# A change to a kernel

A Trainium2 kernel in Tile for eight cores. Each change is traced through the code before it is run; then its result is given, and at the end why.

## The inputs

From the reference program:

~~~python
kernel_name = 'mk_flamingo_gated_d1_seqx_r4_88210a'
~~~

The reference program's inputs, by name, type and shape, before any split over the cores:

~~~text
x: bfloat16 [4, 512, 512]
ctx_1024: bfloat16 [4, 512, 256]
g_xattn: bfloat16 [1]
g_ffn: bfloat16 [1]
L0_xattn_in_proj_w: bfloat16 [512, 256]
L0_xattn_conv_w: bfloat16 [512, 4]
L0_xattn_conv_b: bfloat16 [512]
L0_xattn_x_proj_w: bfloat16 [48, 512]
L0_xattn_dt_proj_w: bfloat16 [512, 16]
L0_xattn_dt_proj_b: bfloat16 [512]
L0_xattn_A_log: bfloat16 [512, 16]
L0_xattn_D: bfloat16 [512]
L0_ffn_gate_w: bfloat16 [8, 512]
L0_ffn_wd: bfloat16 [8, 128, 512]
L0_ffn_bd: bfloat16 [8, 128]
L0_ffn_wu: bfloat16 [8, 512, 128]
L0_ffn_bu: bfloat16 [8, 512]
L0_ffn_ws_d: bfloat16 [128, 512]
L0_ffn_bs_d: bfloat16 [128]
L0_ffn_ws_u: bfloat16 [512, 128]
L0_ffn_bs_u: bfloat16 [512]
~~~

## The kernel

This version passes the check below. Lines that stand in the diff are not repeated here, as marked.

~~~python
import concourse.bass as bass
from concourse import mybir
from concourse.masks import make_identity
from concourse.libnrt import (
    PhysicalAddress,
    get_dma_mask_from_physical,
    logical_to_physical_core_id,
    TRN2_NUM_CORES_PER_NODE as NODE,
)
from concourse.kernels.custom_comms.operand import DstId, remote_transfer
AF = mybir.ActivationFunctionType
ALU = mybir.AluOpType
f32 = mybir.dt.float32
bf = mybir.dt.bfloat16
POOL = mybir.EngineType.Pool
P = 128
L = 512
NS = 16
TC = 256
NCH = L // TC
NB = TC // P
GRP = 4
def input_shard_spec():
# ... lines 24 to 29 stand in the diff
    es = [e for e in range(16) if free >> e & 1][:want]
    assert len(es) == want
    return sum(1 << e for e in es)
def kernel(tc, ins, outs):
    nc = tc.nc
    out = outs[0]
    x, ctx = ins["x"], ins["ctx_1024"]
    V, S, G, T = nc.vector, nc.scalar, nc.gpsimd, nc.tensor
    groups = [list(range(8))]
    pid = nc.sync.partition_id()
# ... lines 40 to 122 stand in the diff
            in0=ident[:].unsqueeze(1).to_broadcast([P, 2, P]),
# ... lines 124 to 150 stand in the diff
            mv = wk.tile([P, 2], f32, name="mv", tag=tagn + "m")
            V.bn_aggr(out=mv[:], in_=st[:])
            ve = wk.tile([P, 1], f32, name="ve", tag=tagn + "e")
            V.tensor_scalar(out=ve[:], in0=mv[:, 1:2], scalar1=1e-5, scalar2=None, op0=ALU.add)
            rs = wk.tile([P, 1], f32, name="rs", tag=tagn + "r")
# ... lines 156 to 285 stand in the diff
            if True:
                for arm in tc.SwitchCoreId([POOL], n=4 * NODE):
                    me = arm.logical % 8
                    first = arm.logical - me
                    base = me - me % 2
                    tr, taken = [], 0
                    for j in range(2):
                        ph = logical_to_physical_core_id(first + base + j, arm.node_id_4, trn_type="TRN2")
                        pa = PhysicalAddress.from_phys(ph)
                        m = _engines(arm.pa.phys, ph, 8, taken)
                        taken |= m
                        tr.append(
                            remote_transfer(
                                dst_ids=[DstId(rid=pa.rid, pnc=pa.pnc)],
                                dma_engine_mask=m,
                                remote_sem=sem.sem,
                                src=yg[:, j, :],
                                dst=rx[:, (me % 2) * 256 : (me % 2 + 1) * 256],
                            )
                        )
# ... lines 306 to 360 stand in the diff
        def gather(c, fo):
            R, sem = Rs[c], cc.sems[NCH + c]
            if True:
                for arm in tc.SwitchCoreId([POOL], n=4 * NODE):
                    me = arm.logical % 8
                    first = arm.logical - me
                    ph = logical_to_physical_core_id(first, arm.node_id_4, trn_type="TRN2")
                    pa = PhysicalAddress.from_phys(ph)
                    cc.remote_dma_fused(
                        [
                            remote_transfer(
                                dst_ids=[DstId(rid=pa.rid, pnc=pa.pnc)],
                                dma_engine_mask=_engines(arm.pa.phys, ph, 8),
                                remote_sem=sem.sem,
                                src=fo[:],
                                dst=R[:, me, :],
                            )
                        ]
# ... lines 379 to 403 stand in the diff
~~~

## The check

Each version is built for the chip and then run in the instruction-level simulator with its race detector on. The run must end, and the outputs must be finite and agree with the reference within bounds. A version can fail by a data race, a semaphore race, a deadlock, NaN or inf, wrong values, a read of memory that it has not written, or a refusal by the build. The simulator fills memory that was never written with NaN and refuses most reads of bytes that still belong to an earlier tile. Tile gives a tile its slot at its first write; tiles of one tag take their slots in the order in which the code first writes them, while other ready work may be reordered; a deadlock over slots is found when the kernel is built.

## Change 1, to the kernel above

~~~diff
--- before.py
+++ after.py
@@ -24,6 +24,10 @@
     return {
         "x": (("core_a", "core_b"), None, None),
         "ctx_1024": (("core_a", "core_b"), None, None),
+        "L0_xattn_dt_proj_w": ("hbm", None),
+        "L0_xattn_dt_proj_b": ("hbm",),
+        "L0_xattn_A_log": ("hbm", None),
+        "L0_xattn_D": ("hbm",),
     }
 def _engines(src, dst, want, taken=0):
     free = get_dma_mask_from_physical(src, dst) & ~taken
@@ -40,83 +44,102 @@
     par = pid % 2
     own = par * 256
     oth = 256 - own
+    pidall = pid
+    pids = nc.scalar.partition_id()
+    pars = pids % 2
+    owns = pars * 256
+    oths = 256 - owns
     from contextlib import ExitStack
     with ExitStack() as es:
         cst = es.enter_context(tc.sbuf_pool(name="cst", bufs=1))
         wk = es.enter_context(tc.sbuf_pool(name="wk", bufs=2))
-        hp = es.enter_context(tc.sbuf_pool(name="hp", bufs=16))
-        atp = es.enter_context(tc.sbuf_pool(name="atp", bufs=24))
+        hp = es.enter_context(tc.sbuf_pool(name="hp", bufs=12))
+        atp = es.enter_context(tc.sbuf_pool(name="atp", bufs=32))
         hcp = es.enter_context(tc.sbuf_pool(name="hcp", bufs=4))
         psB = es.enter_context(tc.psum_pool(name="psB", bufs=3))
-        psY = es.enter_context(tc.psum_pool(name="psY", bufs=1))
-        psF = es.enter_context(tc.psum_pool(name="psF", bufs=4))
+        psY = es.enter_context(tc.psum_pool(name="psY", bufs=2))
+        psF = es.enter_context(tc.psum_pool(name="psF", bufs=3))
         def ftile(shape, dtype=f32):
             return psF.tile(shape, dtype, name="f", tag="f")
+        def btile(shape, dtype=f32):
+            return psB.tile(shape, dtype, name="pb", tag="pb")
+        wz = cst.tile([P, 512], bf, name="wz")
+        V.memset(wz[:], 0.0)
+        ident = cst.tile([P, P], bf, name="ident")
+        make_identity(nc, ident[:])
+        identf = cst.tile([P, P], f32, name="identf")
+        G.tensor_copy(out=identf[:], in_=ident[:])
+        mhalf = cst.tile([P, 1], f32, name="mhalf")
+        G.memset(mhalf[:], -0.5)
+        ebase = cst.tile([P, 2, NS], f32, name="ebase")
+        G.memset(ebase[:], 2.718281828459045)
+        onesf = cst.tile([P, P], f32, name="onesf")
+        G.memset(onesf[:], 1.0)
+        W = ins["L0_xattn_in_proj_w"]
+        CW = ins["L0_xattn_conv_w"]
+        CB = ins["L0_xattn_conv_b"]
+        XP = ins["L0_xattn_x_proj_w"]
         ctxT = cst.tile([P, 2, L], bf, name="ctxT")
         nc.sync.dma_start_transpose(out=ctxT[:], in_=ctx[0])
-        WT = cst.tile([P, 2, 512], bf, name="WT")
-        W = ins["L0_xattn_in_proj_w"]
-        nc.sync.dma_start_transpose(out=WT[:, :, 0:256], in_=W[bass.ds(own, 256), :])
-        nc.sync.dma_start_transpose(out=WT[:, :, 256:512], in_=W[bass.ds(oth, 256), :])
-        cw = cst.tile([P, 4, 4], bf, name="cw")
-        cb = cst.tile([P, 4], bf, name="cb")
-        CW = ins["L0_xattn_conv_w"]
-        CB = ins["L0_xattn_conv_b"]
+        WTs = []
         for i, o in enumerate((own, oth)):
-            nc.sync.dma_start(out=cw[:, 2 * i : 2 * i + 2, :], in_=CW[bass.ds(o, 256), :].rearrange("(a p) k -> p a k", p=P))
-            nc.sync.dma_start(out=cb[:, 2 * i : 2 * i + 2], in_=CB[bass.ds(o, 256)].rearrange("(a p) -> p a", p=P))
-        xpT = cst.tile([P, 4, 48], bf, name="xpT")
-        XP = ins["L0_xattn_x_proj_w"]
-        nc.sync.dma_start_transpose(out=xpT[:, 0:2, :], in_=XP[:, bass.ds(own, 256)])
-        nc.sync.dma_start_transpose(out=xpT[:, 2:4, :], in_=XP[:, bass.ds(oth, 256)])
+            w_ = cst.tile([P, 2, 256], bf, name=f"WT{i}")
+            nc.sync.dma_start_transpose(out=w_[:], in_=W[bass.ds(o, 256), :])
+            WTs.append(w_)
+        xp = cst.tile([48, 2, 256], bf, name="xp")
+        cws, cbs = [], []
+        for i, o in enumerate((owns, oths)):
+            cw = cst.tile([P, 2, 4], bf, name=f"cw{i}")
+            nc.scalar.dma_start(out=cw[:], in_=CW[bass.ds(o, 256), :].rearrange("(a p) k -> p a k", p=P))
+            cws.append(cw)
+        dtw = cst.tile([P, 2, 16], bf, name="dtw")
+        nc.scalar.dma_start(out=dtw[:], in_=ins["L0_xattn_dt_proj_w"][:].rearrange("(a p) r -> p a r", p=P))
+        for i, o in enumerate((owns, oths)):
+            nc.scalar.dma_start(out=xp[:, i, :], in_=XP[:, bass.ds(o, 256)])
+        for i, o in enumerate((owns, oths)):
+            cb = cst.tile([P, 2], bf, name=f"cb{i}")
+            nc.scalar.dma_start(out=cb[:], in_=CB[bass.ds(o, 256)].rearrange("(a p) -> p a", p=P))
+            cbs.append(cb)
+        gts = cst.tile([P, 2], bf, name="gts")
+        alog = cst.tile([P, 2, NS], bf, name="alog")
+        nc.gpsimd.dma_start(out=alog[:], in_=ins["L0_xattn_A_log"][:].rearrange("(a p) n -> p a n", p=P))
+        dtb = cst.tile([P, 2], bf, name="dtb")
+        nc.gpsimd.dma_start(out=dtb[:], in_=ins["L0_xattn_dt_proj_b"][:].rearrange("(a p) -> p a", p=P))
+        nc.gpsimd.dma_start(out=gts[:, 0:1], in_=ins["g_xattn"][:].unsqueeze(0).to_broadcast([P, 1]))
+        nc.gpsimd.dma_start(out=gts[:, 1:2], in_=ins["g_ffn"][:].unsqueeze(0).to_broadcast([P, 1]))
+        dsk = cst.tile([P, 2], bf, name="dsk")
+        nc.gpsimd.dma_start(out=dsk[:], in_=ins["L0_xattn_D"][:].rearrange("(a p) -> p a", p=P))
         xz = cst.tile([P, 2, 512], bf, name="xz")
-        nc.sync.dma_start(out=xz[:], in_=x[0, bass.ds(own, 256), :].rearrange("(a p) l -> p a l", p=P))
-        dtw = cst.tile([P, 2, 16], bf, name="dtw")
-        nc.sync.dma_start(out=dtw[:], in_=ins["L0_xattn_dt_proj_w"][bass.ds(own, 256), :].rearrange("(a p) r -> p a r", p=P))
-        dtb = cst.tile([P, 2], bf, name="dtb")
-        nc.sync.dma_start(out=dtb[:], in_=ins["L0_xattn_dt_proj_b"][bass.ds(own, 256)].rearrange("(a p) -> p a", p=P))
-        alog = cst.tile([P, 2, NS], bf, name="alog")
-        nc.sync.dma_start(out=alog[:], in_=ins["L0_xattn_A_log"][bass.ds(own, 256), :].rearrange("(a p) n -> p a n", p=P))
-        dsk = cst.tile([P, 2], bf, name="dsk")
-        nc.sync.dma_start(out=dsk[:], in_=ins["L0_xattn_D"][bass.ds(own, 256)].rearrange("(a p) -> p a", p=P))
-        gts = cst.tile([P, 2], bf, name="gts")
-        nc.scalar.dma_start(out=gts[:, 0:1], in_=ins["g_xattn"][:].unsqueeze(0).to_broadcast([P, 1]))
-        nc.scalar.dma_start(out=gts[:, 1:2], in_=ins["g_ffn"][:].unsqueeze(0).to_broadcast([P, 1]))
+        nc.scalar.dma_start(out=xz[:], in_=x[0, bass.ds(owns, 256), :].rearrange("(a p) l -> p a l", p=P))
         wdT = cst.tile([P, 4, 1152], bf, name="wdT")
+        wuT = cst.tile([P, 1, 4608], bf, name="wuT")
         nc.sync.dma_start_transpose(out=wdT[:, :, 0:1024], in_=ins["L0_ffn_wd"][:].rearrange("e b d -> (e b) d"))
         nc.sync.dma_start_transpose(out=wdT[:, :, 1024:1152], in_=ins["L0_ffn_ws_d"][:])
-        wuT = cst.tile([P, 1, 4608], bf, name="wuT")
-        nc.sync.dma_start_transpose(out=wuT[:, :, 0:4096], in_=ins["L0_ffn_wu"][:].rearrange("e d b -> (e d) b"))
-        nc.sync.dma_start_transpose(out=wuT[:, :, 4096:4608], in_=ins["L0_ffn_ws_u"][:])
-        gw = cst.tile([8, 512], bf, name="gw")
-        nc.scalar.dma_start(out=gw[:], in_=ins["L0_ffn_gate_w"][:])
-        bdr = cst.tile([1, 1152], bf, name="bdr")
-        nc.scalar.dma_start(out=bdr[:, 0:1024], in_=ins["L0_ffn_bd"][:].rearrange("e b -> (e b)").unsqueeze(0))
-        nc.scalar.dma_start(out=bdr[:, 1024:1152], in_=ins["L0_ffn_bs_d"][:].unsqueeze(0))
-        bu9 = cst.tile([9, 512], bf, name="bu9")
-        nc.scalar.dma_start(out=bu9[0:8, :], in_=ins["L0_ffn_bu"][:])
-        nc.scalar.dma_start(out=bu9[8:9, :], in_=ins["L0_ffn_bs_u"][:].unsqueeze(0))
-        xr = cst.tile([P, NCH, 512], bf, name="xr")
-        nc.sync.dma_start(
-            out=xr[:],
-            in_=x[0].rearrange("(c h t) d -> h t c d", c=NCH, h=2)[bass.ds(par, 1)].squeeze(0),
-        )
-        ident = cst.tile([P, P], bf, name="ident")
-        make_identity(nc, ident[:])
-        ones1 = cst.tile([1, P], bf, name="ones1")
-        G.memset(ones1[:], 1.0)
-        sel = cst.tile([9, 8, P], bf, name="sel")
-        G.tensor_copy(out=sel[:], in_=ident[0:9, 0:8].unsqueeze(2).to_broadcast([9, 8, P]))
-        mhalf = cst.tile([P, 1], f32, name="mhalf")
-        G.memset(mhalf[:], -0.5)
-        cdiag = cst.tile([P, 4, 4, P], bf, name="cdiag")
+        warm = psY.tile([P, 512], f32, name="py")
+        def warmup(k):
+            for _ in range(k):
+                T.matmul(warm[:], wz[:, 0:P], wz[:], start=True, stop=True)
+        warmup(14)
+        cdg = []
         for a in range(4):
-            G.tensor_tensor(
-                out=cdiag[:, a],
+            cd_ = cst.tile([P, 4, P], bf, name=f"cdg{a}")
+            eng = V if a < 2 else G
+            eng.tensor_tensor(
+                out=cd_[:],
                 in0=ident[:].unsqueeze(1).to_broadcast([P, 4, P]),
-                in1=cw[:, a, :].unsqueeze(2).to_broadcast([P, 4, P]),
+                in1=cws[a // 2][:, a % 2, :].unsqueeze(2).to_broadcast([P, 4, P]),
                 op=ALU.mult,
             )
+            cdg.append(cd_)
+        cbf = cst.tile([P, 4], f32, name="cbf")
+        for i in range(2):
+            V.tensor_copy(out=cbf[:, 2 * i : 2 * i + 2], in_=cbs[i][:])
+        dtbf = cst.tile([P, 2], f32, name="dtbf")
+        G.tensor_copy(out=dtbf[:], in_=dtb[:])
+        nA = cst.tile([P, 2, NS], f32, name="nA")
+        G.tensor_tensor(out=nA[:], in0=ebase[:], in1=alog[:], op=ALU.pow)
+        G.tensor_scalar(out=nA[:], in0=nA[:], scalar1=-1.0, scalar2=None, op0=ALU.mult)
+        tg = cst.tile([P, 2], f32, name="tg")
         ddiag = cst.tile([P, 2, P], bf, name="ddiag")
         G.tensor_tensor(
             out=ddiag[:],
@@ -124,27 +147,22 @@
             in1=dsk[:].unsqueeze(2).to_broadcast([P, 2, P]),
             op=ALU.mult,
         )
-        cbf = cst.tile([P, 4], f32, name="cbf")
-        V.tensor_copy(out=cbf[:], in_=cb[:])
-        dtbf = cst.tile([P, 2], f32, name="dtbf")
-        V.tensor_copy(out=dtbf[:], in_=dtb[:])
-        tg = cst.tile([P, 2], f32, name="tg")
-        S.activation(out=tg[:], in_=gts[:], func=AF.Tanh)
-        xs = cst.tile([P, 4, 4 + L], bf, name="xs")
-        G.memset(xs[:, :, 0:4], 0.0)
-        u = cst.tile([P, 4, L], bf, name="u")
+        dtwT = cst.tile([16, 256], bf, name="dtwT")
+        pw = ftile([16, 256], bf)
+        for a in range(2):
+            T.transpose(pw[:, a * P : (a + 1) * P], dtw[:, a, :], ident[:])
+        V.tensor_copy(out=dtwT[:], in_=pw[:])
+        xpT = cst.tile([P, 4, 48], bf, name="xpT")
+        px = ftile([P, 4, 48], bf)
         for a in range(4):
-            pp = ftile([P, L])
-            for k in range(2):
-                T.matmul(pp[:], WT[:, k, a * P : (a + 1) * P], ctxT[:, k, :], start=(k == 0), stop=(k == 1))
-            V.tensor_copy(out=xs[:, a, 4:], in_=pp[:])
-        for a in range(4):
-            pc = ftile([P, L])
-            for k in range(4):
-                T.matmul(pc[:], cdiag[:, a, k, :], xs[:, a, 1 + k : 1 + k + L], start=(k == 0), stop=(k == 3))
-            S.activation(out=u[:, a, :], in_=pc[:], func=AF.Silu, bias=cbf[:, a : a + 1])
-        sz = cst.tile([P, 2, 512], bf, name="sz")
-        szT = cst.tile([P, 4, 256], bf, name="szT")
+            T.transpose(px[:, a, :], xp[:, a // 2, (a % 2) * P : (a % 2 + 1) * P], ident[0:48, 0:48])
+        V.tensor_copy(out=xpT[:], in_=px[:])
+        WdT = cst.tile([P, 4, 256], bf, name="WdT")
+        for i in range(2):
+            pv = ftile([P, 2, 256])
+            for a in range(2):
+                T.matmul(pv[:, a, :], xp[0:16, i, a * P : (a + 1) * P], dtwT[:], start=True, stop=True)
+            S.copy(out=WdT[:, 2 * i : 2 * i + 2, :], in_=pv[:])
         def ln_stats(src, tagn):
             st = wk.tile([P, 6], f32, name="st", tag=tagn + "s")
             V.bn_stats(out=st[:], in_=src)
@@ -156,130 +174,187 @@
             G.tensor_tensor(out=rs[:], in0=ve[:], in1=mhalf[:], op=ALU.pow)
             nb = wk.tile([P, 1], f32, name="nb", tag=tagn + "n")
             V.scalar_tensor_tensor(out=nb[:], in0=mv[:, 0:1], scalar=-1.0, in1=rs[:], op0=ALU.mult, op1=ALU.mult)
-            return rs, nb
+            return rs, nb, mv
+        xs = []
+        for a in range(4):
+            xs_ = cst.tile([P, 4 + L], bf, name=f"xs{a}")
+            G.memset(xs_[:, 0:4], 0.0)
+            xs.append(xs_)
+        u = [cst.tile([P, L], bf, name=f"u{a}") for a in range(4)]
+        S.activation(out=tg[:], in_=gts[:], func=AF.Tanh)
+        def in_proj(a):
+            pp = ftile([P, L])
+            for k in range(2):
+                T.matmul(pp[:], WTs[a // 2][:, k, (a % 2) * P : (a % 2 + 1) * P], ctxT[:, k, :], start=(k == 0), stop=(k == 1))
+            V.tensor_copy(out=xs[a][:, 4:], in_=pp[:])
+        def conv(a):
+            pc = ftile([P, L])
+            for k in range(4):
+                T.matmul(pc[:], cdg[a][:, k, :], xs[a][:, 1 + k : 1 + k + L], start=(k == 0), stop=(k == 3))
+            S.activation(out=u[a][:], in_=pc[:], func=AF.Silu, bias=cbf[:, a : a + 1])
+        pd = [btile([P, L]) for _ in range(2)]
+        pC = btile([16, L])
+        def proj(k):
+            for a in range(2):
+                T.matmul(pd[a][:], WdT[:, k, a * P : (a + 1) * P], u[k][:], start=(k == 0), stop=(k == 3))
+            T.matmul(pC[:], xpT[:, k, 32:48], u[k][:], start=(k == 0), stop=(k == 3))
+        in_proj(0)
+        in_proj(1)
+        conv(0)
+        in_proj(2)
+        conv(1)
+        proj(0)
+        in_proj(3)
+        conv(2)
+        proj(1)
+        conv(3)
+        proj(2)
+        sz = cst.tile([P, 2, 512], bf, name="sz")
         for a in range(2):
-            rs, nb = ln_stats(xz[:, a, :], "z")
+            rs, nb, _ = ln_stats(xz[:, a, :], "z")
             S.activation(out=sz[:, a, :], in_=xz[:, a, :], func=AF.Silu, scale=rs[:, 0:1], bias=nb[:, 0:1])
-        dtwT = cst.tile([16, 256], bf, name="dtwT")
-        pw = ftile([16, 256], bf)
+        proj(3)
+        delta = [cst.tile([P, L], f32, name=f"delta{a}") for a in range(2)]
+        du = [cst.tile([P, L], bf, name=f"du{a}") for a in range(2)]
+        duT = [cst.tile([P, L // P, P], bf, name=f"duT{a}") for a in range(2)]
         for a in range(2):
-            T.transpose(pw[:, a * P : (a + 1) * P], dtw[:, a, :], ident[:])
-        V.tensor_copy(out=dtwT[:], in_=pw[:])
-        gwT = cst.tile([P, 4, 8], bf, name="gwT")
-        pg = ftile([P, 4, 8], bf)
-        for k in range(4):
-            T.transpose(pg[:, k, :], gw[:, k * P : (k + 1) * P], ident[0:8, 0:8])
-        V.tensor_copy(out=gwT[:], in_=pg[:])
-        nA = cst.tile([P, 2, NS], f32, name="nA")
-        aexp = cst.tile([P, 2, NS], f32, name="aexp")
-        delta = cst.tile([P, 2, L], f32, name="delta")
-        du = cst.tile([P, 2, L], bf, name="du")
-        duT = cst.tile([P, L // P, 256], bf, name="duT")
-        dgB = cst.tile([P, L // P, NS, P], bf, name="dgB")
-        Cb = cst.tile([P, NCH, NS, TC], bf, name="Cb")
-        S.activation(out=aexp[:], in_=alog[:], func=AF.Exp)
-        V.tensor_scalar(out=nA[:], in0=aexp[:], scalar1=-1.0, scalar2=None, op0=ALU.mult)
-        def front(c):
-            t0 = c * TC
-            ts = slice(t0, t0 + TC)
-            pd = ftile([48, TC])
-            for k in range(4):
-                T.matmul(pd[:], xpT[:, k, :], u[:, k, ts], start=(k == 0), stop=(k == 3))
-            dtl = wk.tile([16, TC], bf, name="dtl")
-            V.tensor_copy(out=dtl[:], in_=pd[0:16, :])
-            cs = wk.tile([48, TC], bf, name="cs")
-            V.tensor_copy(out=cs[32:48, :], in_=pd[32:48, :])
-            cd = nc.dram_tensor(f"cd{c}", [NS, TC], bf, kind="Internal")
-            nc.sync.dma_start(out=cd[:], in_=cs[32:48, :])
-            nc.sync.dma_start(out=Cb[:, c], in_=cd[:].unsqueeze(0).to_broadcast([P, NS, TC]))
-            dl = wk.tile([P, 2, TC], f32, name="dl")
-            for a in range(2):
-                pt = ftile([P, TC])
-                T.matmul(pt[:], dtwT[:, a * P : (a + 1) * P], dtl[:], start=True, stop=True)
-                ab = wk.tile([P, TC], f32, name="ab")
-                S.activation(out=ab[:], in_=pt[:], func=AF.Abs, bias=dtbf[:, a : a + 1])
-                S.activation(out=ab[:], in_=ab[:], func=AF.Exp, scale=-1.0)
-                S.activation(out=ab[:], in_=ab[:], func=AF.Ln, bias=1.0)
-                V.tensor_scalar(out=dl[:, a, :], in0=pt[:], scalar1=dtbf[:, a : a + 1], scalar2=0.0, op0=ALU.add, op1=ALU.max)
-                V.tensor_tensor(out=delta[:, a, ts], in0=dl[:, a, :], in1=ab[:], op=ALU.add)
-                V.tensor_tensor(out=du[:, a, ts], in0=delta[:, a, ts], in1=u[:, a, ts], op=ALU.mult)
-            for j in range(NB):
-                tb = c * NB + j
-                tsl = slice(tb * P, (tb + 1) * P)
-                pb = ftile([P, NS])
-                for k in range(4):
-                    T.matmul(pb[:], u[:, k, tsl], xpT[:, k, 16:32], start=(k == 0), stop=(k == 3))
-                bt = wk.tile([P, NS, 2], bf, name="bt")
-                V.tensor_copy(out=bt[:], in_=pb[:].unsqueeze(2).to_broadcast([P, NS, 2]))
-                V.tensor_tensor(
-                    out=dgB[:, tb].rearrange("p n (q r) -> p n q r", r=2),
-                    in0=ident[:].rearrange("p (q r) -> p q r", r=2).unsqueeze(1).to_broadcast([P, NS, 64, 2]),
-                    in1=bt[:].unsqueeze(2).to_broadcast([P, NS, 64, 2]),
-                    op=ALU.mult,
-                )
-                pq = ftile([P, 256], bf)
+            S.activation(out=delta[a][:], in_=pd[a][:], func=AF.Softplus, bias=dtbf[:, a : a + 1])
+        cs = cst.tile([16, L], bf, name="cs")
+        V.tensor_copy(out=cs[:], in_=pC[:])
+        cd = nc.dram_tensor("cd", [NS, L], bf, kind="Internal")
+        nc.sync.dma_start(out=cd[:], in_=cs[:])
+        Cb = [[cst.tile([P, GRP, TC], bf, name=f"Cb{c}{g}") for g in range(NS // GRP)] for c in range(NCH)]
+        def cload(c, g):
+            nc.sync.dma_start(
+                out=Cb[c][g][:],
+                in_=cd[g * GRP : (g + 1) * GRP, c * TC : (c + 1) * TC].unsqueeze(0).to_broadcast([P, GRP, TC]),
+            )
+        for g in range(NS // GRP):
+            cload(0, g)
+        bt = cst.tile([P, L // P, NS, 2], bf, name="bt")
+        pB = ftile([P, L // P, NS])
+        for tb in range(L // P):
+            for k in range(4):
+                T.matmul(pB[:, tb, :], u[k][:, tb * P : (tb + 1) * P], xpT[:, k, 16:32], start=(k == 0), stop=(k == 3))
+        V.tensor_copy(out=bt[:], in_=pB[:].unsqueeze(3).to_broadcast([P, L // P, NS, 2]))
+        dgB = [[cst.tile([P, GRP, P], bf, name=f"dgB{tb}{g}") for g in range(NS // GRP)] for tb in range(L // P)]
+        def mk_dgB(tb, g):
+            V.tensor_tensor(
+                out=dgB[tb][g][:].rearrange("p n (q r) -> p n q r", r=2),
+                in0=ident[:].rearrange("p (q r) -> p q r", r=2).unsqueeze(1).to_broadcast([P, GRP, 64, 2]),
+                in1=bt[:, tb, g * GRP : (g + 1) * GRP].unsqueeze(2).to_broadcast([P, GRP, 64, 2]),
+                op=ALU.mult,
+            )
+        for j in range(NB):
+            mk_dgB(j, 0)
+        for a in range(2):
+            V.tensor_tensor(out=du[a][:], in0=delta[a][:], in1=u[a][:], op=ALU.mult)
+            pq = ftile([P, L // P, P], bf)
+            for tb in range(L // P):
+                T.transpose(pq[:, tb, :], du[a][:, tb * P : (tb + 1) * P], ident[:])
+            (V.tensor_copy if a == 0 else S.copy)(out=duT[a][:], in_=pq[:])
+        nc.sync.dma_start_transpose(out=wuT[:, :, 0:4096], in_=ins["L0_ffn_wu"][:].rearrange("e d b -> (e d) b"))
+        nc.sync.dma_start_transpose(out=wuT[:, :, 4096:4608], in_=ins["L0_ffn_ws_u"][:])
+        for g in range(NS // GRP):
+            cload(1, g)
+        xr = cst.tile([P, NCH, 512], bf, name="xr")
+        nc.sync.dma_start(
+            out=xr[:],
+            in_=x[0].rearrange("(c h t) d -> h t c d", c=NCH, h=2)[bass.ds(par, 1)].squeeze(0),
+        )
+        gw = cst.tile([8, 512], bf, name="gw")
+        nc.gpsimd.dma_start(out=gw[:], in_=ins["L0_ffn_gate_w"][:])
+        bd9 = cst.tile([9, P], bf, name="bd9")
+        nc.gpsimd.dma_start(out=bd9[0:8, :], in_=ins["L0_ffn_bd"][:])
+        nc.gpsimd.dma_start(out=bd9[8:9, :], in_=ins["L0_ffn_bs_d"][:].unsqueeze(0))
+        bu9 = cst.tile([9, 512], bf, name="bu9")
+        nc.gpsimd.dma_start(out=bu9[0:8, :], in_=ins["L0_ffn_bu"][:])
+        nc.gpsimd.dma_start(out=bu9[8:9, :], in_=ins["L0_ffn_bs_u"][:].unsqueeze(0))
+        sel = cst.tile([9, 9, P], bf, name="sel")
+        G.tensor_copy(out=sel[:], in_=ident[0:9, 0:9].unsqueeze(2).to_broadcast([9, 9, P]))
+        szT = cst.tile([P, 4, 256], bf, name="szT")
+        gwT = cst.tile([P, 4, 8], f32, name="gwT")
+        S8 = cst.tile([P, 8], f32, name="S8")
+        def late_setup():
+            for tb in range(4):
+                pz = ftile([P, 256], bf)
                 for a in range(2):
-                    T.transpose(pq[:, a * P : (a + 1) * P], du[:, a, tsl], ident[:])
-                S.copy(out=duT[:, tb, :], in_=pq[:])
+                    T.transpose(pz[:, a * P : (a + 1) * P], sz[:, a, tb * P : (tb + 1) * P], ident[:])
+                S.activation(out=szT[:, tb, :], in_=pz[:], func=AF.Copy, scale=tg[:, 0:1])
+            pg = ftile([P, 4, 8], bf)
+            for k in range(4):
+                T.transpose(pg[:, k, :], gw[:, k * P : (k + 1) * P], ident[0:8, 0:8])
+            S.copy(out=gwT[:], in_=pg[:])
+            ps8 = ftile([P, 8])
+            for k in range(4):
+                T.matmul(ps8[:], onesf[:], gwT[:, k, :], start=(k == 0), stop=(k == 3))
+            S.copy(out=S8[:], in_=ps8[:])
         hprev = [[None] * (NS // GRP) for _ in range(2)]
-        yps = {}
-        def ssm(c):
-            t0 = c * TC
-            ts = slice(t0, t0 + TC)
+        pys = {}
+        def ssm_start(c):
             py = psY.tile([P, NB, 256], f32, name="py")
+            pys[c] = py
             for a in range(2):
                 for j in range(NB):
                     tb = c * NB + j
                     T.matmul(
                         py[:, j, a * P : (a + 1) * P],
-                        u[:, a, tb * P : (tb + 1) * P],
+                        u[a][:, tb * P : (tb + 1) * P],
                         ddiag[:, a, :],
                         start=(a == 0 and j == 0),
                         stop=False,
                     )
-                for g in range(NS // GRP):
-                    h = hp.tile([P, GRP, TC], bf, name="h")
-                    for q in range(GRP // 2):
-                        n0 = g * GRP + 2 * q
-                        pb = psB.tile([P, 2, TC], f32, name="pb")
-                        for j in range(NB):
-                            tb = c * NB + j
-                            T.matmul(
-                                pb[:, :, j * P : (j + 1) * P],
-                                duT[:, tb, a * P : (a + 1) * P],
-                                dgB[:, tb, n0 : n0 + 2, :],
-                                start=True,
-                                stop=True,
-                            )
-                        for i in range(2):
-                            n = n0 + i
-                            at = atp.tile([P, TC], f32, name="at")
-                            S.activation(out=at[:], in_=delta[:, a, ts], func=AF.Exp, scale=nA[:, a, n : n + 1])
-                            init = 0.0 if c == 0 else hprev[a][g][:, 2 * q + i, TC - 1 : TC]
-                            V.tensor_tensor_scan(
-                                out=h[:, 2 * q + i, :],
-                                data0=at[:],
-                                data1=pb[:, i, :],
-                                initial=init,
-                                op0=ALU.mult,
-                                op1=ALU.add,
-                            )
-                    hc = hcp.tile([P, GRP, TC], bf, name="hc")
-                    G.tensor_tensor(out=hc[:], in0=h[:], in1=Cb[:, c, g * GRP : (g + 1) * GRP, :], op=ALU.mult)
-                    for i in range(GRP):
-                        last = a == 1 and g == NS // GRP - 1 and i == GRP - 1
-                        for j in range(NB):
-                            T.matmul(
-                                py[:, j, a * P : (a + 1) * P],
-                                hc[:, i, j * P : (j + 1) * P],
-                                ident[:],
-                                start=False,
-                                stop=(last and j == NB - 1),
-                            )
-                    hprev[a][g] = h
+        def ssm(c, a, g):
+            py = pys[c]
+            ts = slice(c * TC, (c + 1) * TC)
+            fin = a == 1 and g == NS // GRP - 1
+            h = hp.tile([P, GRP, TC], bf, name="h")
+            hc = hcp.tile([P, GRP, TC], bf, name="hc")
+            def reduce(i0, n):
+                for i in range(i0, i0 + n):
+                    for j in range(NB):
+                        T.matmul(
+                            py[:, j, a * P : (a + 1) * P],
+                            hc[:, i, j * P : (j + 1) * P],
+                            ident[:],
+                            start=False,
+                            stop=(fin and i == GRP - 1 and j == NB - 1),
+                        )
+            for q in range(GRP // 2):
+                n0 = 2 * q
+                pb = btile([P, 2, TC])
+                for j in range(NB):
+                    tb = c * NB + j
+                    T.matmul(
+                        pb[:, :, j * P : (j + 1) * P],
+                        duT[a][:, tb, :],
+                        dgB[tb][g][:, n0 : n0 + 2, :],
+                        start=True,
+                        stop=True,
+                    )
+                for i in range(n0, n0 + 2):
+                    n = g * GRP + i
+                    at = atp.tile([P, TC], f32, name="at")
+                    S.activation(out=at[:], in_=delta[a][:, ts], func=AF.Exp, scale=nA[:, a, n : n + 1])
+                    init = 0.0 if c == 0 else hprev[a][g][:, i, TC - 1 : TC]
+                    V.tensor_tensor_scan(
+                        out=h[:, i, :],
+                        data0=at[:],
+                        data1=pb[:, i - n0, :],
+                        initial=init,
+                        op0=ALU.mult,
+                        op1=ALU.add,
+                    )
+                    if fin:
+                        V.tensor_tensor(out=hc[:, i, :], in0=h[:, i, :], in1=Cb[c][g][:, i, :], op=ALU.mult)
+                        reduce(i, 1)
+            if not fin:
+                G.tensor_tensor(out=hc[:], in0=h[:], in1=Cb[c][g][:], op=ALU.mult)
+                reduce(0, GRP)
+            hprev[a][g] = h
+        def gate_y(c):
             yg = wk.tile([P, NB, 256], bf, name="yg")
-            for j in range(NB):
-                V.tensor_tensor(out=yg[:, j, :], in0=py[:, j, :], in1=szT[:, c * NB + j, :], op=ALU.mult)
+            V.tensor_tensor(out=yg[:], in0=pys[c][:], in1=szT[:, c * NB : (c + 1) * NB, :], op=ALU.mult)
             return yg
         def exchange(c, yg):
             rx, sem = rxs[c], cc.sems[c]
@@ -306,55 +381,84 @@
                     cc.remote_dma_fused(tr)
                 cc.wait_inc(sem, 16, acquire=[rx[:]])
             return rx
-        def ffn(c, rx):
+        def ffn(c, rx, alloc, early):
             x2 = wk.tile([P, 512], f32, name="x2")
             V.tensor_tensor(out=x2[:], in0=xr[:, c, :], in1=rx[:], op=ALU.add)
-            rs, nb = ln_stats(x2[:], "f")
+            phs = {}
+            def bias(grp):
+                n = 4 if grp < 2 else 1
+                ph = alloc([P, n, P])
+                T.matmul(ph[:], bd9[:], sel[:, grp * 4 : grp * 4 + n, :], start=True, stop=False)
+                phs[grp] = ph
+            if early:
+                for grp in range(3):
+                    bias(grp)
+            rs, nb, mv = ln_stats(x2[:], "f")
             xn = wk.tile([P, 512], bf, name="xn")
-            S.activation(out=xn[:], in_=x2[:], func=AF.Identity, scale=rs[:, 0:1], bias=nb[:, 0:1])
+            S.activation(out=xn[:, 0:256], in_=x2[:, 0:256], func=AF.Identity, scale=rs[:, 0:1], bias=nb[:, 0:1])
+            V.tensor_scalar(out=xn[:, 256:512], in0=x2[:, 256:512], scalar1=rs[:, 0:1], scalar2=nb[:, 0:1], op0=ALU.mult, op1=ALU.add)
+            pf = ftile([P, 4, P])
+            for k in range(4):
+                T.transpose(pf[:, k, :], x2[:, k * P : (k + 1) * P], identf[:])
+            x2T = wk.tile([P, 4, P], f32, name="x2T")
+            S.copy(out=x2T[:], in_=pf[:])
             pT = ftile([P, 4, P], bf)
             for k in range(4):
                 T.transpose(pT[:, k, :], xn[:, k * P : (k + 1) * P], ident[:])
             xnT = wk.tile([P, 4, P], bf, name="xnT")
             V.tensor_copy(out=xnT[:], in_=pT[:])
+            def down(grp):
+                if not early:
+                    bias(grp)
+                ph = phs[grp]
+                for i, e in enumerate(range(grp * 4, min(grp * 4 + 4, 9))):
+                    for k in range(4):
+                        T.matmul(ph[:, i, :], wdT[:, k, e * P : (e + 1) * P], xnT[:, k, :], start=False, stop=(k == 3 and e in (3, 7, 8)))
+            down(0)
             plg = ftile([P, 8])
             for k in range(4):
-                T.matmul(plg[:], xnT[:, k, :], gwT[:, k, :], start=(k == 0), stop=(k == 3))
+                T.matmul(plg[:], x2T[:, k, :], gwT[:, k, :], start=(k == 0), stop=(k == 3))
+            down(1)
+            nm = wk.tile([P, 1], f32, name="nm")
+            V.tensor_scalar(out=nm[:], in0=mv[:, 0:1], scalar1=-1.0, scalar2=None, op0=ALU.mult)
+            lg = wk.tile([P, 8], f32, name="lg")
+            V.scalar_tensor_tensor(out=lg[:], in0=S8[:], scalar=nm[:, 0:1], in1=plg[:], op0=ALU.mult, op1=ALU.add)
             m8 = wk.tile([P, 8], f32, name="m8")
-            V.max(out=m8[:], in_=plg[:])
+            V.max(out=m8[:], in_=lg[:])
             hb = wk.tile([P, 1], f32, name="hb")
             V.tensor_scalar(out=hb[:], in0=m8[:, 0:1], scalar1=m8[:, 1:2], scalar2=-0.5, op0=ALU.add, op1=ALU.mult)
+            lc = wk.tile([P, 8], f32, name="lc")
+            V.tensor_scalar(out=lc[:], in0=lg[:], scalar1=hb[:, 0:1], scalar2=rs[:, 0:1], op0=ALU.add, op1=ALU.mult)
             tnh = wk.tile([P, 8], f32, name="tnh")
-            S.activation(out=tnh[:], in_=plg[:], func=AF.Tanh, bias=hb[:, 0:1])
+            S.activation(out=tnh[:], in_=lc[:], func=AF.Tanh)
             V.tensor_scalar(out=tnh[:], in0=tnh[:], scalar1=1.0, scalar2=0.5, op0=ALU.add, op1=ALU.mult)
             cmb = wk.tile([P, 9], bf, name="cmb")
             G.memset(cmb[:, 8:9], 1.0)
-            V.scalar_tensor_tensor(out=cmb[:, 0:8], in0=plg[:], scalar=m8[:, 1:2], in1=tnh[:], op0=ALU.is_ge, op1=ALU.mult)
+            V.scalar_tensor_tensor(out=cmb[:, 0:8], in0=lg[:], scalar=m8[:, 1:2], in1=tnh[:], op0=ALU.is_ge, op1=ALU.mult)
+            ges = []
+            for grp in (0, 1):
+                ge = wk.tile([P, 4, P], bf, name=f"ge{grp}")
+                S.activation(out=ge[:], in_=phs[grp][:], func=AF.Gelu)
+                ges.append(ge)
+            down(2)
             pcT = ftile([9, P], bf)
             T.transpose(pcT[:], cmb[:], ident[:])
             cT = wk.tile([9, P], bf, name="cT")
             V.tensor_copy(out=cT[:], in_=pcT[:])
-            hT = wk.tile([P, 9, P], bf, name="hT")
-            for grp in range(3):
-                es_ = range(grp * 4, min(grp * 4 + 4, 9))
-                ph = ftile([P, 4, P])
-                for i, e in enumerate(es_):
-                    for k in range(4):
-                        T.matmul(ph[:, i, :], wdT[:, k, e * P : (e + 1) * P], xnT[:, k, :], start=(k == 0), stop=False)
-                    T.matmul(ph[:, i, :], bdr[:, e * P : (e + 1) * P], ones1[:], start=False, stop=True)
-                ge = wk.tile([P, 4, P], bf, name="ge")
-                if grp < 2:
-                    S.activation(out=ge[:], in_=ph[:], func=AF.Gelu)
-                    pbc = ftile([P, 4, P])
-                    for i, e in enumerate(es_):
-                        T.matmul(pbc[:, i, :], sel[:, e, :], cT[:], start=True, stop=True)
-                    V.tensor_tensor(out=hT[:, grp * 4 : grp * 4 + 4, :], in0=ge[:], in1=pbc[:], op=ALU.mult)
-                else:
-                    S.activation(out=hT[:, 8, :], in_=ph[:, 0, :], func=AF.Gelu)
+            hT = [wk.tile([P, 4 if grp < 2 else 1, P], bf, name=f"hT{grp}") for grp in range(3)]
+            pbcs = []
+            for grp in range(2):
+                pbc = ftile([P, 4, P])
+                for i in range(4):
+                    T.matmul(pbc[:, i, :], sel[:, grp * 4 + i, :], cT[:], start=True, stop=True)
+                pbcs.append(pbc)
+            for grp in (0, 1):
+                V.tensor_tensor(out=hT[grp][:], in0=ges[grp][:], in1=pbcs[grp][:], op=ALU.mult)
+            S.activation(out=hT[2][:], in_=phs[2][:], func=AF.Gelu)
             po = ftile([P, 512])
             T.matmul(po[:], cT[:], bu9[:], start=True, stop=False)
-            for e in range(9):
-                T.matmul(po[:], hT[:, e, :], wuT[:, 0, e * 512 : (e + 1) * 512], start=False, stop=(e == 8))
+            for e in (8, 0, 1, 2, 3, 4, 5, 6, 7):
+                T.matmul(po[:], hT[e // 4][:, e % 4, :], wuT[:, 0, e * 512 : (e + 1) * 512], start=False, stop=(e == 7))
             fo = wk.tile([P, 512], bf, name="fo")
             V.scalar_tensor_tensor(out=fo[:], in0=po[:], scalar=tg[:, 1:2], in1=x2[:], op0=ALU.mult, op1=ALU.add)
             return fo
@@ -379,25 +483,41 @@
                     )
                     if me == 0:
                         cc.wait_inc(sem, 64, acquire=[R[:]])
-            with tc.If(pid == 0):
+            with tc.If(pidall == 0):
                 ov = out.rearrange("b (c h t) d -> c h t b d", c=NCH, h=2)
                 rv = R[:].rearrange("p (b h) d -> h p b d", h=2)
                 for hh in range(2):
                     nc.sync.dma_start(out=ov[c, hh], in_=rv[hh])
-        for c in range(NCH):
-            front(c)
-        for tb in range(4):
-            pz = ftile([P, 256], bf)
-            for a in range(2):
-                T.transpose(pz[:, a * P : (a + 1) * P], sz[:, a, tb * P : (tb + 1) * P], ident[:])
-            V.tensor_scalar(out=szT[:, tb, :], in0=pz[:], scalar1=tg[:, 0:1], scalar2=None, op0=ALU.mult)
         rxs = [cst.tile([P, 512], bf, name=f"rx{c}") for c in range(NCH)]
         Rs = [cst.tile([P, 8, 512], bf, name=f"R{c}") for c in range(NCH)]
         cc = es.enter_context(
             tc.collective(replica_groups=groups, shared_outs=[t[:] for t in rxs + Rs], sems=2 * NCH)
         )
-        for c in range(NCH):
-            yg = ssm(c)
-            rx = exchange(c, yg)
-            fo = ffn(c, rx)
-            gather(c, fo)
+        NG = NS // GRP
+        order = [(a, g) for a in range(2) for g in range(NG)]
+        ssm_start(0)
+        for a, g in order:
+            ssm(0, a, g)
+            if a == 0 and g + 1 < NG:
+                for j in range(NB):
+                    mk_dgB(j, g + 1)
+            if a == 0 and g == 1:
+                late_setup()
+            if a == 1:
+                for j in range(NB):
+                    mk_dgB(NB + j, g)
+        yg = gate_y(0)
+        ssm_start(1)
+        ssm(1, 0, 0)
+        rx = exchange(0, yg)
+        ssm(1, 0, 1)
+        ssm(1, 0, 2)
+        ssm(1, 0, 3)
+        fo0 = ffn(0, rx, ftile, False)
+        for g in range(NG):
+            ssm(1, 1, g)
+        yg = gate_y(1)
+        rx = exchange(1, yg)
+        gather(0, fo0)
+        fo1 = ffn(1, rx, btile, True)
+        gather(1, fo1)
~~~

### Trace

1. The diff, in order.
 - Shard spec: dt_proj weight and bias, A_log and D gain an "hbm" axis.
 - Scalar-queue registers `owns`/`oths`; pools become hp 12, atp 32, psB 3, psY 2, psF 3.
 - Constants `wz`, `identf`, `ebase`, `onesf`; loads split into per-half tiles over the sync, scalar and gpsimd queues.
 - `warm` matmuls, `cdg`, `nA` by pow, `WdT`, per-block `xs`/`u`; `proj` into `pd`, `pC`; Softplus.
 - `ssm` per (c, a, g); a vector path for the last group; `gate_y`.
 - `ffn` gets `alloc`/`early`, fp32 logits, bias through `sel`.
 - New top-level order, with `gather(0)` after `exchange(1)`.

2. Shards. `dtw` reads `[:].rearrange("(a p) r -> p a r", p=P)` into [128, 2, 16], so 256 local rows are needed; formerly `bass.ds(own, 256)` took them from 512. Does "hbm" select the same half? x is split over core_a and core_b only, and `rv` reads "(b h)" with h the low bit of `me`. The remaining two-way axis is the pair member, which agrees with `par = pid % 2`. The mesh definition is not printed, but the shapes agree.

3. PSUM banks: 3 + 2 + 3 = 8. `warm` has name "py", [P, 512] f32, 2 KiB. First writes under that name are warm, py0, py1: slot 0, slot 1, then slot 0 after the fourteenth warm-up matmul. Nothing reads `warm`. The count depends on the name serving as tag, as it does for the existing tiles.

4. SBUF bytes per partition. cst: constants to `onesf` 2464; ctxT, WT and xp 5120, giving 7584; small loads about 350; xz 2048; wdT and wuT 18432; cdg 4096; nA, tg, biases and ddiag about 740; dtwT, xpT, WdT 2944; xs 4128; u 4096; sz 2048; delta 4096; du and duT 4096; cs 1024; Cb 8 x 2048 = 16384; bt 256; dgB 16384; xr 2048; gw, bd9, bu9, sel 4608; szT 2048; gwT and S8 160; rx and R 18432. The sum is about 116000. wk holds about 13350 a set, twice 26700. hp 24576, hcp 8192, atp 32768. The total is about 208236. The Trainium skill's SBUF page leaves about 208 KiB, 212992, after the descriptor scratch. It fits by about 4.7 KB with 32-byte rounding; coarser rounding would consume that, so a small doubt remains.

5. Projection. `WdT[m, d]` is the sum over r of xp[r, m] * dtwT[r, d], K = 16 at partitions 0..15. `proj(k)` accumulates in `pd[0]`, `pd[1]`, `pC`, three separate pb banks, start at k = 0 and stop at k = 3. Are open groups mixed in one bank? No: each of the three is 512 f32 wide, which fills a bank alone. Both u and xp use own-then-other order. The pb slots free after the two Softplus reads and the `cs` copy, before `btile` in `ssm` needs them; none of those readers depends on ssm.

6. Shared-bank starts: `pv[:, a, :]` and `pB[:, tb, :]` run complete groups one after another. A later start clears bits, not data, as the Trainium skill's PSUM page says, so finished columns stay. `px` transposes step 48 bf16 elements, 96 bytes, an even run on a 4-byte boundary.

7. Softplus replaces max(x, 0) + ln(1 + exp(-|x|)), the same function. Is it a legal function? The Trainium skill's list of functions is open-ended and does not settle it. `nA` = -(e ** alog): pow on GpSimd with SBUF operands; `rs` already uses pow there. No new GpSimd operand is PSUM: the `cdg`, `sel`, `identf` and `hc` inputs are all SBUF.

8. dgB trips. Before the loop j = 0, 1 make group 0 of blocks 0 and 1. `ssm(0,0,0)` uses them; groups 1..3 follow after g = 0, 1, 2. During a = 1, `mk_dgB(NB + j, g)` makes blocks 2, 3 for g = 0..3, before `ssm(1, 0, 0)`. `Cb[0]` and `Cb[1]` are both loaded. `late_setup` at a = 0, g = 1 writes szT before `gate_y(0)`; sz, tg and gw were written above it.

9. h slots: chunk 0 takes 0..7, `ssm(1,0,0..3)` takes 8..11, and `ssm(1,1,0)` needs h0. Its last reader is `ssm(1,0,0)`, earlier in order, so it frees. Later trips free h1..h3 similarly. `reduce` sees hc written: in the last group V writes `hc[:, i, :]` and then `reduce(i, 1)`; otherwise G writes all four. The closing stop falls at i = 3, j = 1.

10. ffn(0) on three f slots: pf, pT, ph0 fill them; plg can take pf's after `x2T`; ph1 can take pT's after `xnT`; ph2 can take plg's after `lg`. pcT and pbc0 can take those of ph0 and ph1 after the Gelus; pbc1 can take pcT's after `cT`; po can take pbc0's after the hT product. No holder waits for a later tile, so no cycle appears. In ffn(1) the three ph tiles hold all pb slots, but ssm is finished and the rest use psF.

11. Bias: `bd9` against `sel[:, grp*4 : ...]` gives bd9[e, m] over the whole width with start=True; `down` then adds with start=False. With n = 1 for group 2 the width is 128. The nine rows of bd9 and sel are both written.

12. Logits: plg is x2·gw, S8 the column sum of gw on every row, and lg = plg - mean * S8; `lc` scales the centred value by rs. That equals logits of the normalised row, and ordering survives since rs is positive. `lg` has one PSUM input. Transposes and matmuls pair f32 with f32.

13. Communication. exchange(c) uses `cc.sems[c]` and `rxs[c]`, gather uses `cc.sems[NCH + c]` and `Rs[c]`; each is used once. Could moving `gather(0)` behind `exchange(1)` make a cycle? Exchange's count of 16 needs only the pair's sends, and all cores follow one order; gather's wait on core 0 follows its own sends. `fo0` and `fo1` sit in two wk slots. All transposes stay on the sync queue, and the wuT ones precede the collective in the code.

14. The new GpSimd loads write distinct whole tiles or disjoint rows before their readers. The `cd` store and the eight `cload` reads all name the same DRAM tensor, which Tile orders.

15. No fault is established. Residual risks are the thin SBUF margin and Softplus acceptance. The riskiest new access is the ssm reuse of the pb slots of `pd`/`pC`, closed by the Softplus and `cs` reads that release them. The forecast is a pass.

Verdict before the run: it passes the check (chance of passing: 70 in 100).

### Result

The version passed the check.

## Why change 1 passed

A near version deadlocked:

~~~text
concourse.bass_interp.DeadlockException: Deadlock detected!
Tile f_1359 (needed by I-1360, InstMatmult from kernel.py::399) is waiting for a slot of tag 'f' (without tag= or offset=, a tile's tag is its name) of pool 'psF' (bufs=3); all of that tag's slots are held by f_1340, f_1342, f_1344.
If the tiles on a line above must be live at the same time, raise bufs= for their tag or give some of them another tag.
Core 0, ins I-1361, InstMatmult from kernel.py::399 deadlocked waiting for instruction I-1360, InstMatmult from kernel.py::399 to start in instruction I-1361
[cut]
~~~

From that version to this one:

~~~diff
--- before.py
+++ after.py
@@ -382,13 +382,16 @@
                 cc.wait_inc(sem, 16, acquire=[rx[:]])
             return rx
-        def ffn(c, rx, alloc):
+        def ffn(c, rx, alloc, early):
             x2 = wk.tile([P, 512], f32, name="x2")
             V.tensor_tensor(out=x2[:], in0=xr[:, c, :], in1=rx[:], op=ALU.add)
-            phs = []
-            for grp in range(3):
+            phs = {}
+            def bias(grp):
                 n = 4 if grp < 2 else 1
                 ph = alloc([P, n, P])
                 T.matmul(ph[:], bd9[:], sel[:, grp * 4 : grp * 4 + n, :], start=True, stop=False)
-                phs.append(ph)
+                phs[grp] = ph
+            if early:
+                for grp in range(3):
+                    bias(grp)
             rs, nb, mv = ln_stats(x2[:], "f")
             xn = wk.tile([P, 512], bf, name="xn")
@@ -406,8 +409,10 @@
             V.tensor_copy(out=xnT[:], in_=pT[:])
             def down(grp):
+                if not early:
+                    bias(grp)
                 ph = phs[grp]
                 for i, e in enumerate(range(grp * 4, min(grp * 4 + 4, 9))):
                     for k in range(4):
-                        T.matmul(ph[:, i, :], wdT[:, k, e * P : (e + 1) * P], xnT[:, k, :], start=False, stop=(k == 3))
+                        T.matmul(ph[:, i, :], wdT[:, k, e * P : (e + 1) * P], xnT[:, k, :], start=False, stop=(k == 3 and e in (3, 7, 8)))
             down(0)
             plg = ftile([P, 8])
@@ -415,5 +420,4 @@
                 T.matmul(plg[:], x2T[:, k, :], gwT[:, k, :], start=(k == 0), stop=(k == 3))
             down(1)
-            down(2)
             nm = wk.tile([P, 1], f32, name="nm")
             V.tensor_scalar(out=nm[:], in0=mv[:, 0:1], scalar1=-1.0, scalar2=None, op0=ALU.mult)
@@ -432,4 +436,10 @@
             G.memset(cmb[:, 8:9], 1.0)
             V.scalar_tensor_tensor(out=cmb[:, 0:8], in0=lg[:], scalar=m8[:, 1:2], in1=tnh[:], op0=ALU.is_ge, op1=ALU.mult)
+            ges = []
+            for grp in (0, 1):
+                ge = wk.tile([P, 4, P], bf, name=f"ge{grp}")
+                S.activation(out=ge[:], in_=phs[grp][:], func=AF.Gelu)
+                ges.append(ge)
+            down(2)
             pcT = ftile([9, P], bf)
             T.transpose(pcT[:], cmb[:], ident[:])
@@ -444,7 +454,5 @@
                 pbcs.append(pbc)
             for grp in (0, 1):
-                ge = wk.tile([P, 4, P], bf, name="ge")
-                S.activation(out=ge[:], in_=phs[grp][:], func=AF.Gelu)
-                V.tensor_tensor(out=hT[grp][:], in0=ge[:], in1=pbcs[grp][:], op=ALU.mult)
+                V.tensor_tensor(out=hT[grp][:], in0=ges[grp][:], in1=pbcs[grp][:], op=ALU.mult)
             S.activation(out=hT[2][:], in_=phs[2][:], func=AF.Gelu)
             po = ftile([P, 512])
@@ -506,5 +514,5 @@
         ssm(1, 0, 2)
         ssm(1, 0, 3)
-        fo0 = ffn(0, rx, ftile)
+        fo0 = ffn(0, rx, ftile, False)
         for g in range(NG):
             ssm(1, 1, g)
@@ -512,4 +520,4 @@
         rx = exchange(1, yg)
         gather(0, fo0)
-        fo1 = ffn(1, rx, btile)
+        fo1 = ffn(1, rx, btile, True)
         gather(1, fo1)
~~~

The riskiest place is `ffn(0, rx, ftile, False)`, where every FFN tile shares the three slots of tag `f`. In the near version, `ffn` allocated all three `ph` tiles at its top through `alloc`, which was `ftile` in the first call. They stay live until their Gelu, and those Gelus needed a later tile of the same tag: `down` reads `xnT`, copied from `pT`, whose first write comes after that of `pf`. A fourth tile then had no slot to take. The message says so: `f_1359` waits for tag `f` of `psF` (bufs=3), held by `f_1340`, `f_1342`, `f_1344`. The message does not name the variables, but the first hunk puts `cc.wait_inc` at line 382 of the near version, so its line 399 is the transpose into `pf`, the waiter. The holders are then the three `ph` tiles, the last three `f` tiles that the code writes before `pf`.

In the passing version, `early` is False, so `bias(grp)` runs inside `down(grp)`. First writes go pf, pT, ph0, plg, ph1, ph2, pcT, pbc0, pbc1, po. The two Gelus into `ges` read only what `down(0)` and `down(1)` write, so ph0 and ph1 give up their slots without needing a later tile.

The call with `early` True passes `btile`: its three `ph` tiles fill `psB`, while the others use `psF`. By then the code has written every `ssm` tile. The rule, one slot per live tile of a tag, is in the message.

On a chip. No chip run of this version is shown, and a pass in the simulator leaves that open.

The trace in hindsight. The forecast was right. Step 10 decided it: it followed the three `f` slots through `ffn(0)` and separated the `btile` call. Its conclusion stands; it leaves unsaid that ph2 holds its slot until its own Gelu. Step 14 is false in one detail: the two `gts` loads, now on the GpSimd queue, write columns of one tile, not whole tiles or rows. The columns are disjoint, so its conclusion stands. Step 3 rested on the tag defaulting to the name, which the message confirms. The pass settles, for build and simulator only, the doubts on SBUF space in step 4, Softplus in step 7 and the "hbm" shards in step 2.

To carry over. When accumulators are opened early from a pool tag that later tiles share, list first writes in order and check that each holder's last read needs no tile still waiting for that tag.
